# A change to a kernel

A Trainium2 kernel in raw Bass. Each change is traced through the code before it is run; then its result is given, and at the end why.

## The inputs

From the reference program:

~~~python
kernel_name = 'mk_adj_preln_d2_adj_256_a7e1ba'
~~~

The reference program's inputs, by name, type and shape:

~~~text
x: float32 [8, 2048, 256]
adj: int32 [2048, 2048]
L0_gnn_Wq: float32 [256, 256]
L0_gnn_bq: float32 [256]
L0_gnn_Wk: float32 [256, 256]
L0_gnn_bk: float32 [256]
L0_gnn_Wv: float32 [256, 256]
L0_gnn_bv: float32 [256]
L0_gnn_Wo: float32 [256, 256]
L0_gnn_bo: float32 [256]
L0_gnn_gamma: float32 [256]
L0_gnn_beta: float32 [256]
L1_gnn_W: float32 [256, 256]
L1_gnn_a: float32 [128]
~~~

## The kernel

This version passes the check below. Parts that the changes do not touch are left out, as marked.

~~~python
import math
import concourse.bass as bass
from concourse import mybir
from contextlib import ExitStack
ALU = mybir.AluOpType
ACT = mybir.ActivationFunctionType
AX_X = mybir.AxisListType.X
F32 = mybir.dt.float32
F16 = mybir.dt.float16
I32 = mybir.dt.int32
U8 = mybir.dt.uint8
RMAX = bass.bass_isa.ReduceOp.max
P = 128
IW = 512
CHUNK = 256
CLIP = 10.0
EPS = 1e-5
ALPHA = 0.2
LAG = 2
EBUF = 8
def spread(ap, n):
    p, m = ap.shape
    return ap.rearrange("p (a m) -> p a m", a=1).broadcast_to([p, n, m])
def layer0(nc, x, adjT, wqT, bq, wkT, bk, wvT, bv, bv_cols, woT, bo, gamma, beta, x1):
    B, N, F = x.shape
    NT = N // P
    KT = F // P
    D = F // 4
    PAIRS = F // (2 * D)
    IB = N // IW
    NCH = N // CHUNK
    JC = CHUNK // P
    assert PAIRS == KT == 2 and 2 * D == P and JC == 2 and NT % EBUF == 0
    LO, HI = math.exp(-CLIP), math.exp(CLIP)
    G_TR, G_V, G_QK, G_WO = KT * NT // 4, NT // 2, 2 * IB, NT // 2
    G_FIRST = G_TR + G_QK + G_V
    G_B = G_QK + G_TR + G_WO + G_QK + G_V
    T_IB, T_PR, T_B = NT, IB * NT, PAIRS * IB * NT
    C_IB, C_PR, C_B = NCH, IB * NCH, PAIRS * IB * NCH
    S_K, S_Q = 8 * 16, 4 * 16
    with ExitStack() as ctx_:
        def sb(name, shape, dt):
            return ctx_.enter_context(nc.sbuf_tensor(name, shape, dt))
        def sem(name):
            return ctx_.enter_context(nc.semaphore(name))
# ... lines 46 to 60 left out
        bq_c, bk_c = sb("a_bq", [P, PAIRS], F32), sb("a_bk", [P, PAIRS], F32)
        bv_r, bo_r = sb("a_bv", [P, F], F32), sb("a_bo", [P, F], F32)
        gamma_r, beta_r = sb("a_gamma", [P, F], F32), sb("a_beta", [P, F], F32)
        both = sb("a_both", [P, 2, IW], F32)
        h_sum = sb("a_h_sum", [P, KT, NCH], F32)
        v_sum = sb("a_v_sum", [P, PAIRS, NCH], F32)
        bv_c, bv_lo = sb("a_bv_c", [P, PAIRS], F32), sb("a_bv_lo", [P, PAIRS], F32)
        minus_lo = sb("a_minus_lo", [P, 1], F32)
        lo_sum = sb("a_lo_sum", [P, 1], F32)
        rz = sb("a_rz", [P, 2, IW], F32)
        ident = sb("a_ident", [P, P], F32)
        ones = sb("a_ones", [P, D], F32)
        half_neg = sb("a_half", [P, NT], F32)
        stats = sb("a_stats", [P, NT, 6], F32)
        var_eps = sb("a_var", [P, NT], F32)
        mv_x, mv_o = sb("a_mv_x", [P, NT, 2], F32), sb("a_mv_o", [P, NT, 2], F32)
        rstd_x, shift_x = sb("a_rstd_x", [P, NT], F32), sb("a_shift_x", [P, NT], F32)
        rstd_r, shift_r = sb("a_rstd_r", [P, NT], F32), sb("a_shift_r", [P, NT], F32)
        rstd_o = sb("a_rstd_o", [P, NT], F32)
        sc = ctx_.enter_context(nc.psum_tensor("a_sc", [P, 4, IW], F32))
        num = ctx_.enter_context(nc.psum_tensor("a_num", [P, 2, IW], F32))
        den = ctx_.enter_context(nc.psum_tensor("a_den", [P, 2, IW], F32))
# ... lines 83 to 85 left out
        const_ready = sem("a_const_ready")
# ... lines 87 to 92 left out
        pool_step = sem("a_pool_step")
        rstd_ready = sem("a_rstd_ready")
# ... lines 95 to 104 left out
        exp_ready = sem("a_exp_ready")
        cut = sem("a_cut")
        p_ready = sem("a_p_ready")
        both_ready = sem("a_both_ready")
        den_made = sem("a_den_made")
# ... lines 110 to 112 left out
        bv_scaled = sem("a_bv_scaled")
        p_used = sem("a_p_used")
        ln_ready = sem("a_ln_ready")
        rz_ready = sem("a_rz_ready")
        chunk_free = sem("a_chunk_free")
        ctx_added = sem("a_ctx_added")
        ctx_done = sem("a_ctx_done")
# ... lines 120 to 122 left out
        def stage(t):
            return e[:, 2 * (t % 2):2 * (t % 2) + 2, :, :].rearrange("p a b n -> p (a b n)").bitcast(I32)
        def rows_of(dram, b):
            return dram[bass.ds(b, 1), :, :].rearrange("a (t p) f -> p (a t) f", p=P)
        def g_qk1(b):
            return b * G_B + G_FIRST
        def g_tr_next(b):
            return b * G_B + G_FIRST + G_QK
        def g_wo(b, nxt):
            return b * G_B + G_FIRST + G_QK + (G_TR if nxt else 0)
        def g_qk_next(b):
            return b * G_B + G_FIRST + G_QK + G_TR + G_WO
        def g_v_next(b):
            return b * G_B + G_FIRST + G_QK + G_TR + G_WO + G_QK
        @block.sync
        def _(sp):
            sp.dma_start(h[:], rows_of(x, 0)).then_inc(x_in, 16)
            for w, src in ((wq, wqT), (wk, wkT), (wv, wvT), (wo, woT)):
                sp.dma_start(w[:], src.rearrange("(k p) n -> p k n", p=P)).then_inc(weights_in, 16)
            for c, src in ((bq_c, bq), (bk_c, bk), (bv_c, bv_cols)):
                sp.dma_start(c[:], src).then_inc(weights_in, 16)
            for r, src in ((bv_r, bv), (bo_r, bo), (gamma_r, gamma), (beta_r, beta)):
                sp.dma_start(r[:], src.rearrange("(a n) -> a n", a=1).broadcast_to([P, F])).then_inc(weights_in, 16)
            for t in range(NT):
                if t >= 2:
                    sp.wait_ge(mask_built, t - 1)
                sp.dma_start(stage(t), adjT[t * P:(t + 1) * P, :]).then_inc(adj_in[t % 2], 16)
            def stack(g):
                sp.wait_ge(group_free, g + 4 + IB)
                for hd in range(2):
                    mine = slice(hd * D, (hd + 1) * D)
                    for dst, src in ((kh_st, k_hi), (kl_st, k_lo)):
                        sp.dma_start(dst[0:D, hd, :], src[mine, :]).then_inc(k_stacked, 16)
                        sp.dma_start(dst[D:P, hd, :], src[mine, :]).then_inc(k_stacked, 16)
                sp.wait_ge(group_free, g + 4 + 2 * IB)
                for hd in range(2):
                    mine = slice(hd * D, (hd + 1) * D)
                    sp.dma_start(q_st[0:D, hd, :], q_hi[mine, :]).then_inc(q_stacked, 16)
                    sp.dma_start(q_st[D:P, hd, :], q_lo[mine, :]).then_inc(q_stacked, 16)
            def batch(b, nxt):
                sp.dma_start(xr[:], rows_of(x, b)).then_inc(xr_in, 16)
                if nxt:
                    sp.dma_start(h[:], rows_of(x, b + 1)).then_inc(x_in, 16)
                stack(g_qk1(b))
                if nxt:
                    stack(g_qk_next(b))
                sp.wait_ge(out_ready, b + 1)
                sp.dma_start(rows_of(x1, b), o[:]).then_inc(x1_stored, 16)
            sp.sem_inc(x1_stored, 16)
            stack(G_TR)
            with sp.Fori(0, B - 1) as b:
                batch(b, True)
            batch(B - 1, False)
            sp.wait_ge(x1_stored, 16 * (B + 1))
        @block.gpsimd
        def _(pool):
            pool.memset(ident[:], 0.0).then_inc(pool_step, 1)
            pool.memset(ones[:], 1.0).then_inc(const_ready, 1)
            pool.memset(minus_lo[:], -LO).then_inc(const_ready, 1)
            pool.memset(lo_sum[:], CHUNK * LO).then_inc(const_ready, 1)
            pool.memset(half_neg[:], -0.5).then_inc(pool_step, 1)
            pool.wait_ge(pool_step, 2)
            pool.affine_select(out=ident[:], in_=ident[:], compare_op=ALU.not_equal, fill=1.0, base=0,
                               pattern=[[-1, P]], channel_multiplier=1).then_inc(const_ready, 1)
            pool.wait_ge(weights_in, 176)
            def make_rstd(k, mv, rstd):
                pool.wait_ge(mv_ready, k + 1)
                pool.sem_inc(waited, 1)
                nc.gpsimd.tensor_scalar(var_eps[:], mv[:, :, 1], EPS, None, ALU.add).then_inc(pool_step, 1)
                pool.wait_ge(pool_step, k + 3)
                nc.gpsimd.tensor_tensor(rstd[:], var_eps[:], half_neg[:], ALU.pow).then_inc(rstd_ready, 1)
            def batch(b, nxt):
                if nxt:
                    make_rstd(2 * b + 1, mv_x, rstd_x)
                pool.wait_ge(o_ready, (b + 1) * NT)
                nc.gpsimd.tensor_tensor(o[:], o[:], spread(bo_r[:], NT), ALU.add).then_inc(bias_added, 1)
                nc.gpsimd.tensor_tensor(xr[:], xr[:], spread(beta_r[:], NT), ALU.add).then_inc(bias_added, 1)
                make_rstd(2 * b + (2 if nxt else 1), mv_o, rstd_o)
            make_rstd(0, mv_x, rstd_x)
            with pool.Fori(0, B - 1) as b:
                batch(b, True)
            batch(B - 1, False)
        @block.scalar
        def _(act):
            nc.scalar.preload_act_table_set("natural_log_exp_and_others")
            def make_h(t):
                nc.scalar.activation(h[:, t, :], h[:, t, :], ACT.Relu, bias=shift_x[:, t:t + 1],
                                     scale=rstd_x[:, t:t + 1]).then_inc(h_ready, 1)
            def make_o(t):
                nc.scalar.activation(o[:, t, :], xr[:, t, :], ACT.Relu, bias=shift_r[:, t:t + 1],
                                     scale=rstd_r[:, t:t + 1]).then_inc(o_ready, 1)
            def high_halves(first, pr):
                for g in range(G_QK):
                    to, bias = ((k_hi, bk_c), (q_hi, bq_c))[g // IB]
                    act.wait_ge(group_ready, first + g + 1)
                    nc.scalar.activation(to[:, (g % IB) * IW:(g % IB + 1) * IW], sc[:, g % 4, :], ACT.Identity,
                                         bias=bias[:, pr:pr + 1]).then_inc(hi_ready, 1)
            def invert(done, c):
                act.wait_ge(den_made, done + 2)
                act.wait_ge(ctx_added, done + 1)
                nc.scalar.activation(rz[:, c, :], den[:, c, :], ACT.Ln, bias=lo_sum[:]).then_inc(ln_ready, 1)
                act.wait_ge(ln_ready, done + 1)
                nc.scalar.activation(rz[:, c, :], rz[:, c, :], ACT.Exp, scale=-1.0).then_inc(rz_ready, 1)
            def cut_low(at, jt):
                slot = e[:, jt % EBUF, :, :]
                act.wait_ge(exp_ready, at + 1)
                nc.scalar.activation(slot, slot, ACT.Relu, bias=minus_lo[:]).then_inc(cut, 1)
            def scale_v_sums(b):
                act.wait_ge(v_sum_ready, b + 1)
                for pr in range(PAIRS):
                    last = nc.scalar.activation(v_sum[:, pr, :], den[:, 0, pr * NCH:(pr + 1) * NCH], ACT.Identity,
                                                bias=bv_lo[:, pr:pr + 1], scale=LO)
                last.then_inc(v_sum_made, 1)
            def attend(b, pr, nxt):
                t0, c0 = b * T_B + pr * T_PR, b * C_B + pr * C_PR
                def block_of(ib, first):
                    for jt in range(NT):
                        at = t0 + ib * T_IB + jt
                        act.wait_ge(scores_ready, at + 1)
                        act.wait_ge(p_used, at + 1)
                        if jt % JC == 0:
                            act.wait_ge(both_ready, c0 + ib * C_IB + jt // JC + 1)
                        nc.scalar.activation(e[:, jt % EBUF, :, :], sc[:, 2 * (jt % 2):2 * (jt % 2) + 2, :],
                                             ACT.Exp, scale=float(D) ** -0.5).then_inc(exp_ready, 1)
                        if not (first and jt == 0):
                            cut_low(at - 1, (jt - 1) % NT)
                        if first and pr == 1:
                            if nxt:
                                make_h(jt)
                            make_o(jt)
                        if jt % JC == 0 and not (first and jt < LAG * JC):
                            invert(c0 + ib * C_IB + jt // JC - LAG, (jt // JC) % 2)
                if pr == 1:
                    act.wait_ge(xr_in, 16 * b + 16)
                    act.wait_ge(kept, b + 1)
                    if nxt:
                        act.wait_ge(shift_ready, b + 2)
                block_of(0, True)
                with act.Fori(1, IB) as ib:
                    block_of(ib, False)
                cut_low(t0 + T_PR - 1, NT - 1)
                for c in range(LAG):
                    invert(c0 + C_PR - LAG + c, c % 2)
            def batch(b, nxt):
                attend(b, 0, nxt)
                high_halves(g_qk1(b), 1)
                act.wait_ge(x1_stored, 16 * b + 16)
                attend(b, 1, nxt)
                if nxt:
                    high_halves(g_qk_next(b), 0)
                    scale_v_sums(b + 1)
            act.wait_ge(shift_ready, 1)
            for t in range(NT):
                make_h(t)
            act.wait_ge(weights_in, 176)
            high_halves(G_TR, 0)
            act.wait_ge(const_ready, 4)
            act.wait_ge(bv_scaled, 1)
            scale_v_sums(0)
            act.wait_ge(mask_built, NT)
            with act.Fori(0, B - 1) as b:
                batch(b, True)
            batch(B - 1, False)
        @block.vector
        def _(dve):
            dve.sem_inc(group_free, 4)
            dve.sem_inc(chunk_free, 2)
            dve.sem_inc(ctx_added, 2)
            dve.sem_inc(both_ready, EBUF // JC)
            def stats_of(src, t):
                nc.vector.bn_stats(stats[:, t, :], src[:, t, :]).then_inc(stats_made, 1)
            def aggregate(k, mv):
                dve.wait_ge(stats_made, (k + 1) * NT)
                dve.sem_inc(waited, 1)
                for t in range(NT):
                    last = nc.vector.bn_aggr(mv[:, t, :], stats[:, t, :])
                last.then_inc(mv_ready, 1)
            def make_shift(k):
                dve.wait_ge(rstd_ready, k + 1)
                nc.vector.scalar_tensor_tensor(shift_x[:], mv_x[:, :, 0], -1.0, rstd_x[:], ALU.mult,
                                               ALU.mult).then_inc(shift_ready, 1)
            def keep():
                nc.vector.tensor_copy(rstd_r[:], rstd_x[:])
                nc.vector.tensor_copy(shift_r[:], shift_x[:]).then_inc(kept, 1)
            def move_hT(first):
                for g in range(G_TR):
# ... lines 309 to 311 left out
            def low_half(first, g, pr, halves):
# ... lines 313 to 315 left out
                nc.vector.scalar_tensor_tensor(lo[:, cols], sc[:, g % 4, :], bias[:, pr:pr + 1],
                                               hi[:, cols], ALU.add, ALU.subtract).then_inc(group_free, 1)
            def move_v(first, g):
                dve.wait_ge(group_ready, first + g + 1)
                nc.vector.tensor_tensor(v[:, 2 * g:2 * g + 2, :], sc[:, g % 4, :].rearrange("p (a f) -> p a f", a=2),
                                        spread(bv_r[:], 2), ALU.add).then_inc(group_free, 1)
            def sum_h(b, first):
                dve.wait_ge(group_free, first + G_TR + 4)
                nc.vector.reduce_sum(h_sum[:], hT[:].rearrange("p k (c n) -> p k c n", c=NCH),
                                     axis=AX_X).then_inc(h_summed, 1)
            def weigh(at, ib, jt):
                slot = e[:, jt % EBUF, :, :]
                dve.wait_ge(cut, at + 1)
                nc.vector.scalar_tensor_tensor(slot, slot, HI - LO, spread(mask[:, jt, bass.ds(ib * IW, IW)], 2),
                                               ALU.min, ALU.mult).then_inc(p_ready, 1)
            def add_tiles(at, done, jt):
                dve.wait_ge(p_ready, at + 1)
                dve.wait_ge(den_made, done + 1)
                nc.vector.tensor_tensor(both[:], e[:, (jt - 1) % EBUF, :, :], e[:, jt % EBUF, :, :],
                                        ALU.add).then_inc(both_ready, 1)
            def normalise(done, pr, c, cols, fresh):
                dve.wait_ge(rz_ready, done + 1)
                nc.vector.scalar_tensor_tensor(rz[:, c % 2, :], num[:, c % 2, :], v_sum[:, pr, c:c + 1],
                                               rz[:, c % 2, :], ALU.add, ALU.mult).then_inc(chunk_free, 1)
                dve.wait_ge(chunk_free, done + 3)
                if fresh:
                    nc.vector.tensor_copy(cols, rz[:, c % 2, :]).then_inc(ctx_added, 1)
                else:
                    nc.vector.tensor_tensor(cols, cols, rz[:, c % 2, :], ALU.add).then_inc(ctx_added, 1)
            def attend(b, pr, nxt):
                t0, c0 = b * T_B + pr * T_PR, b * C_B + pr * C_PR
                def block_of(ib, first):
                    for jt in range(NT):
                        if jt % JC == 0 and not (first and jt < LAG * JC):
                            c = jt // JC - LAG
                            cols = ctxT[:, pr, bass.ds((ib if c >= 0 else ib - 1) * IW, IW)]
                            normalise(c0 + ib * C_IB + c, pr, c % NCH, cols, c == 0)
                        weigh(t0 + ib * T_IB + jt, ib, jt)
                        if jt % JC == JC - 1:
                            add_tiles(t0 + ib * T_IB + jt, c0 + ib * C_IB + jt // JC, jt)
                        if first and pr == 0 and nxt:
                            if jt == 0:
                                dve.wait_ge(x_in, 16 * b + 32)
                            stats_of(h, jt)
                if pr == 0:
                    dve.wait_ge(v_sum_made, b + 1)
                block_of(0, True)
                if pr == 0 and nxt:
                    aggregate(2 * b + 1, mv_x)
                with dve.Fori(1, IB) as ib:
                    block_of(ib, False)
                for c in range(NCH - LAG, NCH):
                    normalise(c0 + C_PR - NCH + c, pr, c, ctxT[:, pr, N - IW:N], False)
                if pr == 0 and nxt:
                    make_shift(2 * b + 1)
            def centre(t):
                nc.vector.scalar_tensor_tensor(o[:, t, :], o[:, t, :], mv_o[:, t, 0:1], gamma_r[:], ALU.subtract,
                                               ALU.mult).then_inc(post_step, 1)
            def finish(t):
                return nc.vector.scalar_tensor_tensor(o[:, t, :], o[:, t, :], rstd_o[:, t:t + 1], xr[:, t, :],
                                                      ALU.mult, ALU.add)
            def batch(b, nxt):
                attend(b, 0, nxt)
                for g in range(G_QK):
                    low_half(g_qk1(b), g, 1, (2 * b + 1) * G_QK)
                attend(b, 1, nxt)
                nc.vector.drain().then_inc(ctx_done, 1)
                if nxt:
                    dve.wait_ge(h_ready, (b + 2) * NT)
                    move_hT(g_tr_next(b))
                dve.wait_ge(bias_added, 2 * b + 2)
                for g in range(G_WO):
                    dve.wait_ge(group_ready, g_wo(b, nxt) + g + 1)
                    rows = o[:, 2 * g:2 * g + 2, :]
                    nc.vector.tensor_tensor(rows, sc[:, g % 4, :].rearrange("p (a f) -> p a f", a=2), rows,
                                            ALU.add).then_inc(group_free, 1)
                    if g:
                        dve.wait_ge(group_free, g_wo(b, nxt) + g + 4)
                        stats_of(o, 2 * g - 2)
                        stats_of(o, 2 * g - 1)
                dve.wait_ge(group_free, g_wo(b, nxt) + G_WO + 4)
                stats_of(o, NT - 2)
                stats_of(o, NT - 1)
                k = 2 * b + (2 if nxt else 1)
                aggregate(k, mv_o)
                dve.wait_ge(mv_ready, k + 1)
                if nxt:
                    keep()
                    for g in range(G_QK):
                        low_half(g_qk_next(b), g, 0, (2 * b + 2) * G_QK)
                        centre(2 * g)
                        centre(2 * g + 1)
                    sum_h(b + 1, g_tr_next(b))
                    dve.wait_ge(rstd_ready, k + 1)
                    for g in range(G_V):
                        move_v(g_v_next(b), g)
                        dve.wait_ge(post_step, b * NT + 2 * g + 2)
                        finish(2 * g)
                        last = finish(2 * g + 1)
                else:
                    for t in range(NT):
                        centre(t)
                    dve.wait_ge(rstd_ready, k + 1)
                    for t in range(NT):
                        dve.wait_ge(post_step, b * NT + t + 1)
                        last = finish(t)
                last.then_inc(out_ready, 1)
            dve.wait_ge(x_in, 16)
            for t in range(NT):
                stats_of(h, t)
            aggregate(0, mv_x)
            make_shift(0)
            dve.wait_ge(shift_ready, 1)
            keep()
            for t in range(NT):
                dve.wait_ge(adj_in[t % 2], 16 * (t // 2 + 1))
                nc.vector.tensor_scalar(mask[:, t, :], stage(t), 0.0, None, ALU.not_equal).then_inc(mask_built, 1)
            dve.wait_ge(weights_in, 176)
            move_hT(0)
            for g in range(G_QK):
                low_half(G_TR, g, 0, 0)
            nc.vector.tensor_scalar(bv_lo[:], bv_c[:], CHUNK * LO, None, ALU.mult).then_inc(bv_scaled, 1)
            sum_h(0, 0)
            for g in range(G_V):
# ... lines 440 to 444 left out
        def _(pe):
            pe.wait_ge(const_ready, 4)
            pe.sem_inc(p_used, EBUF)
            pe.sem_inc(den_made, 1)
            def group(g):
                pe.wait_ge(group_free, g + 1)
            def transpose_h(first, tiles):
                for g in range(G_TR):
                    group(first + g)
                    pe.wait_ge(h_ready, tiles + 4 * (g // KT) + 4)
                    for k in range(4):
                        t = 4 * (g // KT) + k
                        last = nc.tensor.transpose(sc[:, g % 4, k * P:(k + 1) * P],
                                                   h[:, t, (g % KT) * P:(g % KT + 1) * P], ident[:])
                    last.then_inc(group_ready, 1)
# ... lines 460 to 486 left out
            def score(ib, jt):
                rows = slice(jt * P, (jt + 1) * P)
                for hd in range(2):
                    out = sc[:, 2 * (jt % 2) + hd, :]
                    q = q_st[:, hd, bass.ds(ib * IW, IW)]
                    nc.tensor.matmul(out, kh_st[:, hd, rows], q, start=True, stop=False)
                    last = nc.tensor.matmul(out, kl_st[:, hd, rows], q, start=False, stop=True)
                last.then_inc(scores_ready, 1)
            def sum_v(b):
# ... lines 496 to 500 left out
                last.then_inc(v_sum_ready, 1)
            def apply(at, done, jt, pr):
                c = (jt // JC) % 2
                if jt % JC == 0:
                    pe.wait_ge(chunk_free, done + 1)
                pe.wait_ge(p_ready, at + 1)
                for hd in range(2):
                    last = nc.tensor.matmul(num[hd * D:(hd + 1) * D, c, :],
                                            v[:, jt, pr * P + hd * D:pr * P + (hd + 1) * D],
                                            e[:, jt % EBUF, hd, :], start=(jt % JC == 0), stop=(jt % JC == JC - 1))
                last.then_inc(p_used, 1)
            def sum_weights(done, c):
                pe.wait_ge(both_ready, done + 1 + EBUF // JC)
                for hd in range(2):
                    last = nc.tensor.matmul(den[hd * D:(hd + 1) * D, c % 2, :], ones[:], both[:, hd, :],
                                            start=True, stop=True)
                last.then_inc(den_made, 1)
            def attend(b, pr):
                t0, c0 = b * T_B + pr * T_PR, b * C_B + pr * C_PR
                pe.wait_ge(k_stacked, (b * PAIRS + pr + 1) * S_K)
                pe.wait_ge(q_stacked, (b * PAIRS + pr + 1) * S_Q)
                score(0, 0)
                score(0, 1)
                if pr == 0:
                    pe.wait_ge(v_sum_made, b + 1)
                def block_of(ib, first, last):
                    for jt in range(NT):
                        at, chunk = t0 + ib * T_IB + jt, c0 + ib * C_IB + jt // JC
                        if jt + 2 < NT or not last:
                            pe.wait_ge(exp_ready, at + 1)
                            score(ib + (jt + 2) // NT, (jt + 2) % NT)
                        if jt % JC == 0 and not (first and jt == 0):
                            sum_weights(chunk - 1, (jt // JC - 1) % NCH)
                        apply(at, chunk, jt, pr)
                block_of(0, True, False)
                with pe.Fori(1, IB - 1) as ib:
                    block_of(ib, False, False)
                block_of(IB - 1, False, True)
                sum_weights(c0 + C_PR - 1, NCH - 1)
            def batch(b, nxt):
                pe.wait_ge(group_free, g_qk1(b) + 4)
                attend(b, 0)
                project_qk(g_qk1(b), 1)
                pe.wait_ge(group_free, g_qk1(b) + G_QK + 4)
                attend(b, 1)
                if nxt:
                    transpose_h(g_tr_next(b), (b + 1) * NT)
                pe.wait_ge(ctx_done, b + 1)
                project_context(g_wo(b, nxt))
                if nxt:
                    pe.wait_ge(group_free, g_tr_next(b) + G_TR + 4)
                    project_qk(g_qk_next(b), 0)
                    project_v(g_v_next(b))
                    sum_v(b + 1)
# ... lines 555 to 563 left out
def layer1(nc, x1, adjT, w, a, s_dram, out):
    B, N, F = x1.shape
    NT, KT, D = N // P, F // P, F // 4
    HEADS = F // D
    HW = 2 * IW
    FX = F + 2 * HEADS
    NH = KT * N // HW
    TB = NH * NT
    PB = 4
    TK = IW // P
    G_TR, G_PJ = KT * NT // 4, NT
    G_PREP = G_TR + G_PJ + 2
    G_END = 3
    ROWS, MEAN = G_PREP - 2, G_PREP - 1
# ... lines 578 to 589 left out
    with ExitStack() as ctx_:
        def sb(name, shape, dt):
            return ctx_.enter_context(nc.sbuf_tensor(name, shape, dt))
        def sem(name):
            return ctx_.enter_context(nc.semaphore(name))
# ... lines 595 to 611 left out
        ones = sb("b_ones", [P, 32], F32)
# ... lines 613 to 622 left out
        rz = sb("b_rz", [P, TK, 2, 2], F32)
        stats = sb("b_stats", [P, NT, 6], F32)
        mv = sb("b_mv", [P, NT, 2], F32)
        var_eps, half_neg = sb("b_var", [P, NT], F32), sb("b_half", [P, NT], F32)
        rstd, shift = sb("b_rstd", [P, NT], F32), sb("b_shift", [P, NT], F32)
        num = ctx_.enter_context(nc.psum_tensor("b_num", [P, 2, 2, IW], F32))
        den = ctx_.enter_context(nc.psum_tensor("b_den", [P, 2, IW], F32))
        pj = ctx_.enter_context(nc.psum_tensor("b_pj", [P, 2, IW], F32))
# ... lines 631 to 635 left out
        const_ready = sem("b_const_ready")
        pool_step = sem("b_pool_step")
# ... lines 638 to 645 left out
        rstd_ready = sem("b_rstd_ready")
# ... lines 647 to 671 left out
        def groups_of(first, nxt):
            return [g for g in order if (nxt or g[0] == "end") and not (first and g[:2] == ("end", -1))]
# ... lines 674 to 677 left out
        def last_banks():
            used = G_PREP + len(groups_of(True, True)) + len(groups_of(False, False))
            return [(used + k) % 2 for k in range(G_END)]
# ... lines 681 to 685 left out
        def stage(t):
            return p[:, t % 2, :, :].rearrange("p a n -> p (a n)").bitcast(I32)
        def stage_h(t):
            return p[:, 2 + t % 2, 0, :].bitcast(F16)
        def rows_of(dram, b):
            return dram[bass.ds(b, 1), :, :].rearrange("a (t p) f -> p (a t) f", p=P)
# ... lines 692 to 695 left out
        def _(sp):
            sp.dma_start(hv[:], rows_of(x1, 0)).then_inc(x_in, 16)
            sp.dma_start(wx[:, :, 0:F], w.rearrange("(k p) n -> p k n", p=P)).then_inc(weights_in, 16)
            sp.dma_start(a_r[:], a.rearrange("(a n) -> a n", a=1).broadcast_to([P, 2 * D])).then_inc(weights_in, 16)
            for t in range(NT):
                if t >= 2:
                    sp.wait_ge(mask_built, 2 * (t - 1))
                sp.dma_start(stage(t), adjT[t * P:(t + 1) * P, :]).then_inc(adj_in[t % 2], 16)
            def rows_out(b):
                sp.wait_ge(prep_free, b * G_PREP + ROWS + 1)
                sp.sem_inc(waited, 1)
                sp.dma_start(s_dram, s_rows[:]).then_inc(s_out, 16)
                sp.wait_ge(s_out, 16 * b + 16)
                sp.sem_inc(waited, 1)
            def spread_s(b, heads):
                for hd in heads:
                    row = s_dram[hd * NT:(hd + 1) * NT, :].rearrange("(a t) p -> a (t p)", a=1)
                    sp.dma_start(r[:, hd, :], row.broadcast_to([P, N])).then_inc(s_in[hd], 16)
            def load_part(b, n, first):
                if not (first and n < 2):
                    sp.wait_ge(out_stored[n % 2], 16 * (2 * b + n // 2))
                    sp.sem_inc(waited, 1)
                sp.dma_start(xr[:, n % 2, :, :], part_of(x1, b, n)).then_inc(xr_in[n % 2], 16)
            def store_part(b, n):
                sp.wait_ge(out_ready, b * NH + n + 1)
                sp.sem_inc(waited, 1)
                sp.dma_start(part_of(out, b, n), xr[:, n % 2, :, :]).then_inc(out_stored[n % 2], 16)
            def batch(b, first, nxt):
                load_part(b, 0, first)
                if not first:
                    sp.wait_ge(p_ready, b * TB)
                    sp.sem_inc(waited, 1)
                spread_s(b, (2, 3))
                if nxt:
                    sp.wait_ge(u_ready[1], b + 1)
                    sp.sem_inc(waited, 1)
                    sp.dma_start(hv[:], rows_of(x1, b + 1)).then_inc(x_in, 16)
                if not first:
                    store_part(b - 1, 3)
                load_part(b, 1, first)
                store_part(b, 0)
                load_part(b, 2, first)
                store_part(b, 1)
                load_part(b, 3, first)
                if nxt:
                    for hd in (2, 3):
                        sp.wait_ge(s_in[hd], 16 * b + 16)
                        sp.sem_inc(waited, 1)
                    rows_out(b + 1)
                    sp.wait_ge(p_ready, b * TB + TB // 2)
                    sp.sem_inc(waited, 1)
                    spread_s(b + 1, (0, 1))
                store_part(b, 2)
            rows_out(0)
            spread_s(0, (0, 1))
            batches(sp, batch)
            store_part(B - 1, 3)
            for k in range(2):
                sp.wait_ge(out_stored[k], 16 * B * NH // 2)
        @block.gpsimd
        def _(pool):
            pool.memset(ident[:], 0.0).then_inc(pool_step, 1)
            pool.memset(half_neg[:], -0.5).then_inc(pool_step, 1)
            pool.memset(ones[:], 1.0).then_inc(const_ready, 1)
            pool.memset(ones_h[:], 1.0).then_inc(const_ready, 1)
            pool.wait_ge(pool_step, 2)
            pool.affine_select(out=ident[:], in_=ident[:], compare_op=ALU.not_equal, fill=1.0, base=0,
                               pattern=[[-1, P]], channel_multiplier=1).then_inc(const_ready, 1)
            with pool.Fori(0, B) as b:
                pool.wait_ge(mv_ready, b + 1)
                pool.sem_inc(waited, 1)
                nc.gpsimd.tensor_scalar(var_eps[:], mv[:, :, 1], EPS, None, ALU.add).then_inc(pool_step, 1)
                pool.wait_ge(pool_step, b + 3)
                nc.gpsimd.tensor_tensor(rstd[:], var_eps[:], half_neg[:], ALU.pow).then_inc(rstd_ready, 1)
                pool.wait_ge(dmax_ready, b + 1)
                pool.sem_inc(waited, 1)
                nc.gpsimd.partition_all_reduce(top[:], dmax[:], P, RMAX).then_inc(top_ready, 1)
# ... lines 773 to 775 left out
            def make_h(b):
                act.wait_ge(shift_ready, b + 1)
                for t in range(NT):
                    nc.scalar.activation(hv[:, t, :], hv[:, t, :], ACT.Relu, bias=shift[:, t:t + 1],
                                         scale=rstd[:, t:t + 1]).then_inc(h_ready, 1)
# ... lines 781 to 810 left out
            def exp_neg(b, n):
                act.wait_ge(neg_ready, b * NH + n + 1)
                nc.scalar.activation(neg[:], neg[:], ACT.Exp).then_inc(neg_exp, 1)
            def batch(b, first, nxt):
                at = bank_of(first, nxt)
                def move(k0, k1):
                    if nxt:
                        for k in range(k0, k1):
                            move_group(b + 1, k, at[("prep", k)])
                if not first:
                    copy_sums(b - 1, 3)
                make_r(b, (2, 3))
                if not first:
                    exp_neg(b - 1, 3)
                copy_sums(b, 0)
                exp_neg(b, 0)
                if nxt:
                    make_h(b + 1)
                copy_sums(b, 1)
                move(0, 6)
                exp_neg(b, 1)
                move(6, G_TR + G_PJ)
                copy_sums(b, 2)
                move(ROWS, ROWS + 1)
                if nxt:
                    make_gq(b + 1)
                    move(MEAN, MEAN + 1)
                exp_neg(b, 2)
                if nxt:
                    make_r(b + 1, (0, 1))
# ... lines 841 to 850 left out
            def stats_of(t):
                nc.vector.bn_stats(stats[:, t, :], hv[:, t, :]).then_inc(stats_made, 1)
            def aggregate(b):
                dve.wait_ge(stats_made, (b + 1) * NT)
                dve.sem_inc(waited, 1)
                for t in range(NT):
                    last = nc.vector.bn_aggr(mv[:, t, :], stats[:, t, :])
                last.then_inc(mv_ready, 1)
            def make_shift(b):
                dve.wait_ge(rstd_ready, b + 1)
                nc.vector.scalar_tensor_tensor(shift[:], mv[:, :, 0], -1.0, rstd[:], ALU.mult,
                                               ALU.mult).then_inc(shift_ready, 1)
# ... lines 863 to 909 left out
            def batch(b, first, nxt):
                at = bank_of(first, nxt)
                if not first:
                    dve.wait_ge(p_ready, b * TB)
                nc.vector.tensor_copy(q[:], q_next[:]).then_inc(q_taken, 1)
                dve.wait_ge(q_taken, b + 1)
                for n in range(NH):
                    if n % 2 == 0:
                        dve.wait_ge(r_ready, b * HEADS + n + 2)
                    for jt in range(NT):
                        weigh(b, n, jt)
                        i = n * NT + jt
                        if i in (4, 5):
                            make_u(b, i - 2)
                        if jt == 6 and not (first and n == 0):
                            bb, nn = (b, n - 1) if n else (b - 1, 3)
                            finish_sums(bb, nn, [at[("end", n - 1, k)] for k in range(G_END)])
                        if jt == 9 and not (first and n == 0):
                            finish_elu(*((b, n - 1) if n else (b - 1, 3)))
                        if nxt:
                            if 10 <= i < 10 + NT:
                                if i == 10:
                                    dve.wait_ge(x_in, 16 * b + 32)
                                stats_of(i - 10)
                            if i == 26:
                                aggregate(b + 1)
                            if i == 28:
                                make_shift(b + 1)
                            if i == 49:
                                take_s(b + 1)
                            if i == 50:
                                scale_top(b + 1)
                            if i in (52, 53):
                                make_u(b + 1, i - 52)
# ... lines 944 to 1005 left out
            def finish(b, n, k, bank):
                pe.wait_ge(sums_copied, 2 * (b * NH + n) + min(k, 1) + 1)
                src = den_s[:, n % 2, :] if k == 0 else num_s[:, n % 2, k - 1, :]
                for i in range(TK):
                    last = nc.tensor.transpose(pj[:, bank, i * P:(i + 1) * P], src[:, i * P:(i + 1) * P], ident[:])
                last.then_inc(end_ready, 1)
# ... lines 1012 to 1015 left out
            def batch(b, first, nxt):
                groups, at = groups_of(first, nxt), bank_of(first, nxt)
                if first:
                    before = [(prep_free, ROWS + 1), (prep_free, MEAN + 1)]
                else:
                    before = [released(b - 1, g_) for g_ in order[-2:]]
                frees = before + [released(b, g_) for g_ in groups]
                done = 0
                for n in range(NH):
                    s, pr = n % 2, n // 2
                    m = b * NH + n
                    rows = (n % 2) * HW
                    if not (first and n < 2):
                        pe.wait_ge(sums_copied, 2 * (m - 1))
                    if n % 2 == 0:
                        if n == 0:
                            pe.wait_ge(prep_free, (b + 1) * G_PREP)
                        pe.wait_ge(u_ready[pr], b + 1)
                    for ib in range(2):
                        alone = lone[0:1, rows + ib * IW:rows + (ib + 1) * IW]
                        for k in range(2):
                            nc.tensor.matmul(num[k * D:(k + 1) * D, s, ib, :],
                                             mean_v[0:1, pr * P + k * D:pr * P + (k + 1) * D], alone,
                                             start=True, stop=False)
                    for ib in range(2):
                        alone = lone[0:1, rows + ib * IW:rows + (ib + 1) * IW]
                        for k in range(2):
                            c = 2 * k + ib
                            nc.tensor.matmul(den[c * 32:(c + 1) * 32, s, :], ones[0:1, :], alone,
                                             start=True, stop=False)
                    for jt in range(NT):
                        end = jt == NT - 1
                        pe.wait_ge(p_ready, b * TB + n * NT + jt + 1)
                        for ib in range(2):
                            for k in range(2):
                                nc.tensor.matmul(num[k * D:(k + 1) * D, s, ib, :],
                                                 u[:, jt, pr * P + k * D:pr * P + (k + 1) * D],
                                                 p[:, jt % PB, k, ib * IW:(ib + 1) * IW], start=False, stop=end)
                        for ib in range(2):
                            for k in range(2):
                                c = 2 * k + ib
                                last = nc.tensor.matmul(den[c * 32:(c + 1) * 32, s, :], g32[:, jt, 2 * pr + k, :],
                                                        p[:, jt % PB, k, ib * IW:(ib + 1) * IW],
                                                        start=False, stop=end)
                        last.then_inc(p_used, 1)
                        for g_ in behind[n * NT + jt]:
                            if g_ not in at:
                                continue
                            pe.wait_ge(*frees[done])
                            done += 1
                            if g_[0] == "prep":
                                prepare(b + 1, g_[1], at[g_])
                            else:
                                bb, nn = (b, g_[1]) if g_[1] >= 0 else (b - 1, 3)
                                finish(bb, nn, g_[2], at[g_])
# ... lines 1071 to 1097 left out
def kernel(**inputs):
# ... lines 1099 to 1104 left out
    def put(name, a):
        a = _np.ascontiguousarray(a)
        arrays[name] = a
        return nc.dram_tensor(name, a.shape, _mybir.dt.from_np(a.dtype), kind="ExternalInput").ap()
    x = _np.asarray(inputs["x"])
    B, N, F = x.shape
# ... lines 1111 to 1118 left out
    x1 = nc.dram_tensor("x1", (B, N, F), f32, kind="Internal").ap()
    s_rows = nc.dram_tensor("s_rows", (4 * N // P, P), f32, kind="Internal").ap()
    out = nc.dram_tensor("out", (B, N, F), f32, kind="ExternalOutput").ap()
# ... lines 1122 to 1126 left out
~~~

## The check

Each version is built for the chip and then run in the instruction-level simulator with its race detector on. The run must end, and the outputs must be finite and agree with the reference within bounds. A version can fail by a data race, a semaphore race, a deadlock, NaN or inf, wrong values, a read of memory that it has not written, or a refusal by the build. The simulator fills memory that was never written with NaN and refuses most reads of bytes that still belong to an earlier tile.

## Change 1, to the kernel above

~~~diff
--- before.py
+++ after.py
@@ -16,7 +16,8 @@
 CLIP = 10.0
 EPS = 1e-5
 ALPHA = 0.2
-LAG = 2
+BEHIND = 2
+LAG = 3
 EBUF = 8
 def spread(ap, n):
     p, m = ap.shape
@@ -61,19 +62,17 @@
         bq_c, bk_c = sb("a_bq", [P, PAIRS], F32), sb("a_bk", [P, PAIRS], F32)
         bv_r, bo_r = sb("a_bv", [P, F], F32), sb("a_bo", [P, F], F32)
         gamma_r, beta_r = sb("a_gamma", [P, F], F32), sb("a_beta", [P, F], F32)
-        both = sb("a_both", [P, 2, IW], F32)
+        both = sb("a_both", [P, 2, 2, IW], F32)
         h_sum = sb("a_h_sum", [P, KT, NCH], F32)
         v_sum = sb("a_v_sum", [P, PAIRS, NCH], F32)
         bv_c, bv_lo = sb("a_bv_c", [P, PAIRS], F32), sb("a_bv_lo", [P, PAIRS], F32)
-        minus_lo = sb("a_minus_lo", [P, 1], F32)
-        lo_sum = sb("a_lo_sum", [P, 1], F32)
-        rz = sb("a_rz", [P, 2, IW], F32)
+        consts = sb("a_consts", [P, 3], F32)
+        minus_lo, lo_sum, half_neg = (consts[:, i:i + 1] for i in range(3))
+        part = sb("a_part", [P, IW], F32)
         ident = sb("a_ident", [P, P], F32)
         ones = sb("a_ones", [P, D], F32)
-        half_neg = sb("a_half", [P, NT], F32)
         stats = sb("a_stats", [P, NT, 6], F32)
-        var_eps = sb("a_var", [P, NT], F32)
-        mv_x, mv_o = sb("a_mv_x", [P, NT, 2], F32), sb("a_mv_o", [P, NT, 2], F32)
+        mv = sb("a_mv", [P, NT, 2], F32)
         rstd_x, shift_x = sb("a_rstd_x", [P, NT], F32), sb("a_shift_x", [P, NT], F32)
         rstd_r, shift_r = sb("a_rstd_r", [P, NT], F32), sb("a_shift_r", [P, NT], F32)
         rstd_o = sb("a_rstd_o", [P, NT], F32)
@@ -113,7 +112,7 @@
         bv_scaled = sem("a_bv_scaled")
         p_used = sem("a_p_used")
         ln_ready = sem("a_ln_ready")
-        rz_ready = sem("a_rz_ready")
+        inverse_ready = sem("a_inverse_ready")
         chunk_free = sem("a_chunk_free")
         ctx_added = sem("a_ctx_added")
         ctx_done = sem("a_ctx_done")
@@ -178,27 +177,27 @@
         def _(pool):
             pool.memset(ident[:], 0.0).then_inc(pool_step, 1)
             pool.memset(ones[:], 1.0).then_inc(const_ready, 1)
-            pool.memset(minus_lo[:], -LO).then_inc(const_ready, 1)
-            pool.memset(lo_sum[:], CHUNK * LO).then_inc(const_ready, 1)
-            pool.memset(half_neg[:], -0.5).then_inc(pool_step, 1)
+            pool.memset(minus_lo, -LO).then_inc(const_ready, 1)
+            pool.memset(lo_sum, CHUNK * LO).then_inc(const_ready, 1)
+            pool.memset(half_neg, -0.5).then_inc(pool_step, 1)
             pool.wait_ge(pool_step, 2)
             pool.affine_select(out=ident[:], in_=ident[:], compare_op=ALU.not_equal, fill=1.0, base=0,
                                pattern=[[-1, P]], channel_multiplier=1).then_inc(const_ready, 1)
             pool.wait_ge(weights_in, 176)
-            def make_rstd(k, mv, rstd):
+            def make_rstd(k, rstd):
                 pool.wait_ge(mv_ready, k + 1)
                 pool.sem_inc(waited, 1)
-                nc.gpsimd.tensor_scalar(var_eps[:], mv[:, :, 1], EPS, None, ALU.add).then_inc(pool_step, 1)
+                nc.gpsimd.tensor_scalar(rstd[:], mv[:, :, 1], EPS, None, ALU.add).then_inc(pool_step, 1)
                 pool.wait_ge(pool_step, k + 3)
-                nc.gpsimd.tensor_tensor(rstd[:], var_eps[:], half_neg[:], ALU.pow).then_inc(rstd_ready, 1)
+                nc.gpsimd.tensor_tensor(rstd[:], rstd[:], half_neg.broadcast_to([P, NT]), ALU.pow).then_inc(rstd_ready, 1)
             def batch(b, nxt):
                 if nxt:
-                    make_rstd(2 * b + 1, mv_x, rstd_x)
+                    make_rstd(2 * b + 1, rstd_x)
                 pool.wait_ge(o_ready, (b + 1) * NT)
                 nc.gpsimd.tensor_tensor(o[:], o[:], spread(bo_r[:], NT), ALU.add).then_inc(bias_added, 1)
                 nc.gpsimd.tensor_tensor(xr[:], xr[:], spread(beta_r[:], NT), ALU.add).then_inc(bias_added, 1)
-                make_rstd(2 * b + (2 if nxt else 1), mv_o, rstd_o)
-            make_rstd(0, mv_x, rstd_x)
+                make_rstd(2 * b + (2 if nxt else 1), rstd_o)
+            make_rstd(0, rstd_x)
             with pool.Fori(0, B - 1) as b:
                 batch(b, True)
             batch(B - 1, False)
@@ -218,15 +217,15 @@
                     nc.scalar.activation(to[:, (g % IB) * IW:(g % IB + 1) * IW], sc[:, g % 4, :], ACT.Identity,
                                          bias=bias[:, pr:pr + 1]).then_inc(hi_ready, 1)
             def invert(done, c):
-                act.wait_ge(den_made, done + 2)
+                act.wait_ge(den_made, done + 3)
+                nc.scalar.activation(den[:, c, :], den[:, c, :], ACT.Ln, bias=lo_sum).then_inc(ln_ready, 1)
+                act.wait_ge(ln_ready, done + 1)
                 act.wait_ge(ctx_added, done + 1)
-                nc.scalar.activation(rz[:, c, :], den[:, c, :], ACT.Ln, bias=lo_sum[:]).then_inc(ln_ready, 1)
-                act.wait_ge(ln_ready, done + 1)
-                nc.scalar.activation(rz[:, c, :], rz[:, c, :], ACT.Exp, scale=-1.0).then_inc(rz_ready, 1)
+                nc.scalar.activation(part[:], den[:, c, :], ACT.Exp, scale=-1.0).then_inc(inverse_ready, 1)
             def cut_low(at, jt):
                 slot = e[:, jt % EBUF, :, :]
                 act.wait_ge(exp_ready, at + 1)
-                nc.scalar.activation(slot, slot, ACT.Relu, bias=minus_lo[:]).then_inc(cut, 1)
+                nc.scalar.activation(slot, slot, ACT.Relu, bias=minus_lo).then_inc(cut, 1)
             def scale_v_sums(b):
                 act.wait_ge(v_sum_ready, b + 1)
                 for pr in range(PAIRS):
@@ -287,11 +286,11 @@
         def _(dve):
             dve.sem_inc(group_free, 4)
             dve.sem_inc(chunk_free, 2)
-            dve.sem_inc(ctx_added, 2)
+            dve.sem_inc(ctx_added, 1)
             dve.sem_inc(both_ready, EBUF // JC)
             def stats_of(src, t):
                 nc.vector.bn_stats(stats[:, t, :], src[:, t, :]).then_inc(stats_made, 1)
-            def aggregate(k, mv):
+            def aggregate(k):
                 dve.wait_ge(stats_made, (k + 1) * NT)
                 dve.sem_inc(waited, 1)
                 for t in range(NT):
@@ -299,7 +298,7 @@
                 last.then_inc(mv_ready, 1)
             def make_shift(k):
                 dve.wait_ge(rstd_ready, k + 1)
-                nc.vector.scalar_tensor_tensor(shift_x[:], mv_x[:, :, 0], -1.0, rstd_x[:], ALU.mult,
+                nc.vector.scalar_tensor_tensor(shift_x[:], mv[:, :, 0], -1.0, rstd_x[:], ALU.mult,
                                                ALU.mult).then_inc(shift_ready, 1)
             def keep():
                 nc.vector.tensor_copy(rstd_r[:], rstd_x[:])
@@ -331,17 +330,17 @@
             def add_tiles(at, done, jt):
                 dve.wait_ge(p_ready, at + 1)
                 dve.wait_ge(den_made, done + 1)
-                nc.vector.tensor_tensor(both[:], e[:, (jt - 1) % EBUF, :, :], e[:, jt % EBUF, :, :],
+                nc.vector.tensor_tensor(both[:, (jt // JC) % 2, :, :], e[:, (jt - 1) % EBUF, :, :], e[:, jt % EBUF, :, :],
                                         ALU.add).then_inc(both_ready, 1)
             def normalise(done, pr, c, cols, fresh):
-                dve.wait_ge(rz_ready, done + 1)
-                nc.vector.scalar_tensor_tensor(rz[:, c % 2, :], num[:, c % 2, :], v_sum[:, pr, c:c + 1],
-                                               rz[:, c % 2, :], ALU.add, ALU.mult).then_inc(chunk_free, 1)
+                dve.wait_ge(inverse_ready, done + 1)
+                nc.vector.scalar_tensor_tensor(part[:], num[:, c % 2, :], v_sum[:, pr, c:c + 1],
+                                               part[:], ALU.add, ALU.mult).then_inc(chunk_free, 1)
                 dve.wait_ge(chunk_free, done + 3)
                 if fresh:
-                    nc.vector.tensor_copy(cols, rz[:, c % 2, :]).then_inc(ctx_added, 1)
+                    nc.vector.tensor_copy(cols, part[:]).then_inc(ctx_added, 1)
                 else:
-                    nc.vector.tensor_tensor(cols, cols, rz[:, c % 2, :], ALU.add).then_inc(ctx_added, 1)
+                    nc.vector.tensor_tensor(cols, cols, part[:], ALU.add).then_inc(ctx_added, 1)
             def attend(b, pr, nxt):
                 t0, c0 = b * T_B + pr * T_PR, b * C_B + pr * C_PR
                 def block_of(ib, first):
@@ -361,7 +360,7 @@
                     dve.wait_ge(v_sum_made, b + 1)
                 block_of(0, True)
                 if pr == 0 and nxt:
-                    aggregate(2 * b + 1, mv_x)
+                    aggregate(2 * b + 1)
                 with dve.Fori(1, IB) as ib:
                     block_of(ib, False)
                 for c in range(NCH - LAG, NCH):
@@ -369,7 +368,7 @@
                 if pr == 0 and nxt:
                     make_shift(2 * b + 1)
             def centre(t):
-                nc.vector.scalar_tensor_tensor(o[:, t, :], o[:, t, :], mv_o[:, t, 0:1], gamma_r[:], ALU.subtract,
+                nc.vector.scalar_tensor_tensor(o[:, t, :], o[:, t, :], mv[:, t, 0:1], gamma_r[:], ALU.subtract,
                                                ALU.mult).then_inc(post_step, 1)
             def finish(t):
                 return nc.vector.scalar_tensor_tensor(o[:, t, :], o[:, t, :], rstd_o[:, t:t + 1], xr[:, t, :],
@@ -397,7 +396,7 @@
                 stats_of(o, NT - 2)
                 stats_of(o, NT - 1)
                 k = 2 * b + (2 if nxt else 1)
-                aggregate(k, mv_o)
+                aggregate(k)
                 dve.wait_ge(mv_ready, k + 1)
                 if nxt:
                     keep()
@@ -423,7 +422,7 @@
             dve.wait_ge(x_in, 16)
             for t in range(NT):
                 stats_of(h, t)
-            aggregate(0, mv_x)
+            aggregate(0)
             make_shift(0)
             dve.wait_ge(shift_ready, 1)
             keep()
@@ -445,7 +444,7 @@
         def _(pe):
             pe.wait_ge(const_ready, 4)
             pe.sem_inc(p_used, EBUF)
-            pe.sem_inc(den_made, 1)
+            pe.sem_inc(den_made, 2)
             def group(g):
                 pe.wait_ge(group_free, g + 1)
             def transpose_h(first, tiles):
@@ -512,7 +511,7 @@
             def sum_weights(done, c):
                 pe.wait_ge(both_ready, done + 1 + EBUF // JC)
                 for hd in range(2):
-                    last = nc.tensor.matmul(den[hd * D:(hd + 1) * D, c % 2, :], ones[:], both[:, hd, :],
+                    last = nc.tensor.matmul(den[hd * D:(hd + 1) * D, c % 2, :], ones[:], both[:, c % 2, hd, :],
                                             start=True, stop=True)
                 last.then_inc(den_made, 1)
             def attend(b, pr):
@@ -523,19 +522,24 @@
                 score(0, 1)
                 if pr == 0:
                     pe.wait_ge(v_sum_made, b + 1)
+                def follow(ib, jt, first):
+                    chunk = c0 + ib * C_IB + jt // JC
+                    if jt % JC == 0 and not first:
+                        sum_weights(chunk - 1, (jt // JC - 1) % NCH)
+                    apply(t0 + ib * T_IB + jt, chunk, jt % NT, pr)
                 def block_of(ib, first, last):
                     for jt in range(NT):
-                        at, chunk = t0 + ib * T_IB + jt, c0 + ib * C_IB + jt // JC
                         if jt + 2 < NT or not last:
-                            pe.wait_ge(exp_ready, at + 1)
+                            pe.wait_ge(exp_ready, t0 + ib * T_IB + jt + 1)
                             score(ib + (jt + 2) // NT, (jt + 2) % NT)
-                        if jt % JC == 0 and not (first and jt == 0):
-                            sum_weights(chunk - 1, (jt // JC - 1) % NCH)
-                        apply(at, chunk, jt, pr)
+                        if not (first and jt < BEHIND):
+                            follow(ib, jt - BEHIND, first and jt == BEHIND)
                 block_of(0, True, False)
                 with pe.Fori(1, IB - 1) as ib:
                     block_of(ib, False, False)
                 block_of(IB - 1, False, True)
+                for k in range(BEHIND):
+                    follow(IB, k - BEHIND, False)
                 sum_weights(c0 + C_PR - 1, NCH - 1)
             def batch(b, nxt):
                 pe.wait_ge(group_free, g_qk1(b) + 4)
~~~

### Trace

1. Hunks in order.
 - Constants: `BEHIND = 2` is new and `LAG` goes from 2 to 3.
 - Buffers: `both` gains a slot dimension. `minus_lo`, `lo_sum` and `half_neg` become columns of `consts`. `rz` (two slots) is replaced by one-slot `part`. `var_eps` goes, and `mv_x`/`mv_o` become one `mv`. `rz_ready` is renamed `inverse_ready`.
 - Pool: the memsets take the columns, and `make_rstd` works in place in `rstd`.
 - ScalarE: `invert` waits `den_made` at done+3, runs Ln in place in `den[:, c, :]` (PSUM), then Exp into `part`. `cut_low` takes the new `minus_lo`.
 - VectorE: the `ctx_added` seed goes from 2 to 1, `aggregate` uses `mv`, `add_tiles` writes `both[:, (jt // JC) % 2]`, and `normalise` uses `part`.
 - PE: the `den_made` seed goes from 1 to 2, `sum_weights` reads `both[:, c % 2]`, and `follow` trails the loop position by two tiles.
 - The ScalarE and VectorE loops that use `LAG` are not in the diff, so their printed text stays with LAG = 3.

2. Do the constants and the shared `mv` hold? `half_neg` is written by Pool with `pool_step`, and `pool.wait_ge(pool_step, 2)` precedes its use. The other two columns raise `const_ready`, and ScalarE has `act.wait_ge(const_ready, 4)` before attention. The three columns occupy different bytes. For `mv`, `make_shift(2b+1)` reads it on VectorE before `aggregate(k)` for `o`. That later write comes after the `rstd_ready` wait in `make_shift`, so Pool has finished its read. `centre` reads the `o` statistics, and `dve.wait_ge(rstd_ready, k + 1)` stands before the next batch. These accesses are ordered.

3. Is `rstd` in place ordered? The add raises `pool_step`, `pool.wait_ge(pool_step, k + 3)` has two seeds plus k+1 adds, and the pow follows. The intermediate in `rstd_x` appears only after `mv_ready`, while `keep()` of the previous round precedes that aggregate on VectorE. No early reader is seen.

4. Does `both` with two slots keep its reader? `add_tiles` for chunk m waits `den_made >= m + 1`. With seed 2, that means m-1 sums done, namely chunks 0 to m-2. The slot's previous reader, `sum_weights(m-2)`, has finished. At m=0 and m=1 the seed suffices. The PE side reads `both[:, c % 2]` with c = m mod NCH, and NCH is even (`NT % EBUF == 0` and JC = 2), so the parities agree there.

5. Is single-slot `part` safe? Exp for chunk m waits `ctx_added >= m + 1`. With seed 1, that means m additions, through chunk m-1. The last reader of `part` is the addition or copy that raises `ctx_added`. Closed by that wait. The multiply inside `normalise` is separated from the addition by `chunk_free >= m + 3`, seed 2 plus m+1.

6. Does any wait form a cycle? Take a middle chunk k.
 - ScalarE runs invert(k-3) after exp(2k). It needs `den_made >= k`, hence `sum_weights(k-3)`.
 - PE issues that sum in `follow` at position jt = 2(k-2)+2 = 2k-2, which needs exp(2k-2), already issued. It also needs `both_ready` from VectorE at tile 2k-5, and that tile needs cut(2k-5), made after exp(2k-4).
 - The `chunk_free` wait for apply of chunk k-3 needs normalise(k-5), at VectorE tile 2k-4, fed by invert(k-5) at ScalarE tile 2k-4.
 - `p_used` at distance 8 leaves room for two trailing tiles.
 All of these lie earlier than exp(2k), so no deadlock appears.

7. Which `den` slot does `invert` use? PE writes `den[hd * D:(hd + 1) * D, c % 2, :]` with c = the chunk's own index: chunk 0 in slot 0, chunk 1 in slot 1. ScalarE calls `invert(c0 + ib * C_IB + jt // JC - LAG, (jt // JC) % 2)`. With LAG = 2, jt//JC and jt//JC-2 had the same parity. With LAG = 3 they do not.
 - First trip: jt = 6, jt//JC = 3, done = 0, slot 3 % 2 = 1. Chunk 0's sum is in slot 0.
 - Next: jt = 8, done = 1, slot 0, although chunk 1 is in slot 1.
 - Across blocks: ib = 1, jt = 0, done = NCH-3 (odd), slot 0; that sum is in slot 1.
 - Tail: `invert(c0 + C_PR - LAG + c, c % 2)` with c = 0 gives chunk C_PR-3 (odd) and slot 0. Wrong again.
 C_IB and C_PR are even, so no base repairs the parity.

8. What orders that wrong-slot access? At jt = 6, `act.wait_ge(den_made, done + 3)` is 3, so seed 2 plus one sum: only `sum_weights(0)` need be complete. Ln then reads and rewrites slot 1. `sum_weights(1)` writes slot 1 at PE position jt = 6: it follows exp_ready(6) and `score(0, 8)`, and needs `both_ready` of chunk 1. ScalarE at tile 6 runs exp(6), cut_low(5), then this Ln. Neither waits for the other: the PE waits before `sum_weights(1)`, among them exp(6), `p_ready`, `both_ready` and earlier `chunk_free` values, are for counts none of which is raised after Ln of chunk 0. So a TensorE write and a ScalarE read and write meet in one PSUM bank, unordered. The Trainium skill's PSUM page says two engines on one bank and quadrant raise a collision, and that guarding is by bank.

9. Could the correct slot also have been guarded? For slot chunk%2, apply(m) waits `chunk_free >= m + 1`, so normalise(m-2) and its Exp are done before `sum_weights(m)`. That protection exists only for the matching slot. For the wrong slot, chunk 0's Ln competes with chunk 1's sum.

10. Would values survive if the timing happened to separate them? If Ln runs first, slot 1 may hold nothing written by this kernel (lines of `sum_v` are left out), which could give NaN. If the sum runs first, chunk 0 is divided by chunk 1's denominator. Later, slot contents are logarithms taken a second time or the neighbour's sums. No schedule gives a right result.

11. Weighing: buffers, seeds and the PE shift are consistent, but the slot argument of `invert` still assumes an even lag. The earliest consequence, in the first attention block at jt = 6, is an unordered access to one `den` bank by ScalarE and TensorE, which a race detector should report. NaN and wrong values are the next candidates. The forecast is a data race.

Verdict before the run: it fails with a data race (chance of passing: 3 in 100).

### Result

The version read memory that it had not written, or went out of bounds.

~~~text
RuntimeError: Attempt to read data for psum tensor a_den (id: 3) accessed memory that's uninitialized
~~~

## Trying a fix

Step 7 found it: `invert` for chunk 0 selects slot 1. The message's `a_den` is `den`; Ln there likely reads slot 1 before chunk 1's sum. The id, 3, is the tensor's. Both printed calls need the completed chunk's parity, shifted by `LAG`.

~~~diff
--- before.py
+++ after.py
@@ -251,5 +251,5 @@
                             make_o(jt)
                         if jt % JC == 0 and not (first and jt < LAG * JC):
-                            invert(c0 + ib * C_IB + jt // JC - LAG, (jt // JC) % 2)
+                            invert(c0 + ib * C_IB + jt // JC - LAG, (jt // JC - LAG) % 2)
                 if pr == 1:
                     act.wait_ge(xr_in, 16 * b + 16)
@@ -262,5 +262,5 @@
                 cut_low(t0 + T_PR - 1, NT - 1)
                 for c in range(LAG):
-                    invert(c0 + C_PR - LAG + c, c % 2)
+                    invert(c0 + C_PR - LAG + c, (c - LAG) % 2)
             def batch(b, nxt):
                 attend(b, 0, nxt)
~~~

Both calls now pick the slot the sum wrote, because `C_IB` and `C_PR` are even. The `den_made` wait covers that sum. Before a slot is summed again, `apply` has waited on `chunk_free`, so Ln and Exp are done. No count or buffer changes. The remaining risk is a second fault hidden by the early stop, in the shared `mv`, single `part` or trailing PE loop. Their recounted waits hold, so a pass is likely. Chance of passing: 90 in 100.

The patched version passed the check.

The run confirms that the two slot arguments cure the refused read and that the outputs agree; the version was not run on a chip. The patch adds no order and gives up no part of the change. No run tested the tail hunk alone. The cause's "likely" can be firmer: `scale_v_sums`, the one earlier printed reader of `den`, reads slot 0 only and stands unchanged in the version that passes.

## Why change 1 failed

The deciding rule is that an inversion must read the slot into which the sum of its own chunk was written, after a wait that covers that sum. It comes from the code. Before the change the even `LAG = 2` gave the loop position and the finished chunk the same parity, so the old arguments were right.

A chip would be harmed: wrong sums would be inverted on any schedule, and by the Trainium skill's PSUM page Ln meeting TensorE's write in one bank and quadrant is an error (not run).

The trace in hindsight. Step 7 found the faulty slot. Step 11 went wrong in the ranking: it called the unordered access "the earliest consequence" and left the unwritten slot to "NaN and wrong values".

Step 10 had the decisive fact, "slot 1 may hold nothing written by this kernel", but did not follow it to a refused read. The check's own words list a read of unwritten memory as a separate failure. The printed code showed the likely order: after exp(6), ScalarE has only `cut_low(5)` before Ln, whose `den_made` wait covers `sum_weights(0)` alone. PE must still issue `score(0, 8)` and finish `sum_weights(1)`. Which comes first was not computed from costs.

The collision of step 8 stands for the failing version. In the patched version Ln and the sums of one slot are ordered by `den_made` and `chunk_free`, as step 9 says.

To carry over. When a pipeline lag changes by an amount that is not a multiple of the number of slots, as here by one with two slots, recompute every slot index taken from the loop position modulo that number against the index the producer used. If the consumer's first read lands in a slot that its wait does not cover and nothing printed has filled, weigh an unwritten read before a race.
